# A change to a kernel

A Trainium2 kernel in Tile. Each change is traced through the code before it is run; then its result is given, and at the end why.

## The inputs

From the reference program:

~~~python
kernel_name = 'mk_prb_d1_jaxref_r2_1632b0'
~~~

The reference program's inputs, by name, type and shape:

~~~text
L0_attn_x: float32 [8, 1024, 512]
L0_attn_wq: float32 [512, 16, 32]
L0_attn_wk: float32 [512, 16, 32]
L0_attn_wv: float32 [512, 16, 32]
L0_attn_wo: float32 [512, 512]
L0_attn_omega: float32 [128, 32]
L0_attn_ln1_g: float32 [512]
L0_attn_ln1_b: float32 [512]
L0_attn_w1: float32 [512, 2048]
L0_attn_b1: float32 [2048]
L0_attn_w2: float32 [2048, 512]
L0_attn_b2: float32 [512]
L0_attn_ln2_g: float32 [512]
L0_attn_ln2_b: float32 [512]
L0_ffn_W_r: float32 [512, 512]
L0_ffn_W_k: float32 [512, 512]
L0_ffn_W_v: float32 [512, 512]
L0_ffn_mu_r: float32 [512]
L0_ffn_mu_k: float32 [512]
~~~

## The kernel

This version passes the check below.

~~~python
import heapq
import math
from contextlib import ExitStack
from itertools import islice
import concourse.bass as bass
import concourse.tile as tile
from concourse import mybir
from concourse._compat import with_exitstack
F32 = mybir.dt.float32
F16 = mybir.dt.float16
I32 = mybir.dt.int32
AF = mybir.ActivationFunctionType
ALU = mybir.AluOpType
AX = mybir.AxisListType
PSUM = bass.MemoryType.PSUM
DRAM = bass.MemoryType.DRAM
NB, S, D = 8, 1024, 512
H, HK, M = 16, 32, 128
FF = 2048
NG = 4
BLK = 512
XO = 16
NBK = NB * S // BLK
SX = 4.0
SW = 256.0
SV = 4.0
SU = 16.0
SG = 16.0
SKA = 4.0
KSC = 32.0 ** -0.25
EPSP = 0.375
LNA = math.log(EPSP / (1e-6 * 128.0 ** 0.5))
ZSUM = 2.0 ** 8
BF16 = mybir.dt.bfloat16
QLO = ['p', 'v', 'p', 'v']
BF16 = mybir.dt.bfloat16
NU = NB * 8
KPOOL = {"v", "skk", "e2", "ekh", "ekl", "kvp0", "kvp1", "kvp2", "kvp3", "kvb0", "kvb1", "kvb2", "kvb3",
         "xt", "nbL", "mvL", "mxk", "bik", "nsqk", "kvr", "kvz", "eps"}
CPOOL = {"xb", "mx4", "xs", "df", "xm", "kr", "rsg"}
QPOOL = {"xq", "skq", "eq", "pq", "nm", "rc", "ot", "oT", "mxq", "biq", "nsqq", "zq", "epq", "w1s"}
U2_BUFS = 6
WPOOL = {"v": 4, "q": 1}
LASTF = 10
CM0 = 6
TK = 72.55
TQ = 72.6
TC = 78.8
TM = 81.6
QT = (0.68, 0.77, 0.86, 0.95)
QDT = (0.27, 0.49)
QDF = (0.45, 0.75)
QF = (0.10, 0.30, 0.52, 0.90)
@with_exitstack
def block_kernel(ctx, tc, x, wq, wk, wv, wo, om3, ln1_g, ln1_b, w1, b1, w2, b2,
                 ln2_g, ln2_b, wr, wkk, wvv, mu_r, mu_k, out):
    nc = tc.nc
    dram = ctx.enter_context(tc.tile_pool(name="dram", bufs=1, space=DRAM))
    xn_d = [dram.tile([128, D], F32, name=f"xnd{i}") for i in range(NB * 8)]
    xt_d = [dram.tile([128, 2, 4, BLK], F16, name=f"xtd{i}") for i in range(NBK)]
    w1_d = [dram.tile([128, 2, 4, 128], F16, name=f"w1d{i}") for i in range(16)]
    w2_d = [dram.tile([128, 2, 512], F16, name=f"w2d{i}") for i in range(16)]
    z_d = [dram.tile([128, NG, 2, 4, 33], F16, name=f"zd{i}") for i in range(NB)]
    ep_d = [dram.tile([128, NG, 4, 33], F32, name=f"epd{i}") for i in range(NB)]
    ff_d = [dram.tile([128, D], F32, name=f"ffd{i}") for i in range(NB * 8)]
    pmm = ctx.enter_context(tc.tile_pool(name="pmm", bufs=2, space=PSUM))
    mem = {"n": 0}
    def mmt(shape, name):
        mem["n"] += 1
        if "px" in mem and mem["n"] % 3 == 0:
            return mem["px"].tile(shape, F32, name=name, tag="mm")
        return pmm.tile(shape, F32, name=name, tag="mm")
    wp = ctx.enter_context(tc.tile_pool(name="wA", bufs=1))
    sp = ctx.enter_context(tc.tile_pool(name="spA", bufs=2))
    low = ExitStack()
    early = ExitStack()
    proj = ExitStack()
    last = ExitStack()
    qctx = ExitStack()
    mctx = ExitStack()
    pools = {}
    P = {}
    pin = {"pe": None}
    def open_k():
        pools["wk"] = early.enter_context(tc.tile_pool(name="wK", bufs=1, side="right"))
        pools["k"] = early.enter_context(tc.tile_pool(name="spK", bufs=2, side="right"))
    def open_c():
        pools["wc"] = low.enter_context(tc.tile_pool(name="wC", bufs=1))
        pools["c"] = low.enter_context(tc.tile_pool(name="spC", bufs=2))
    def open_q():
        early.close()
        pools["wq"] = qctx.enter_context(tc.tile_pool(name="wQ", bufs=1, side="right"))
        pools["q"] = qctx.enter_context(tc.tile_pool(name="spQ", bufs=2, side="right"))
    def open_m():
        low.close()
        pools["wm"] = mctx.enter_context(tc.tile_pool(name="wM", bufs=1))
        pools["m"] = mctx.enter_context(tc.tile_pool(name="spM", bufs=2))
    def open_p():
        mem["px"] = proj.enter_context(tc.tile_pool(name="pmx", bufs=1, space=PSUM))
        pac = proj.enter_context(tc.tile_pool(name="pac", bufs=1, space=PSUM))
        ppj = proj.enter_context(tc.tile_pool(name="ppj", bufs=2, space=PSUM, side="right"))
        P["pj"] = (ppj, "pj", [128, 2, 4, 128])
        P["ac"] = (pac, "ac", [128, 512])
        mem["ac"] = pst("kac", "ac")
    def after(ins, name):
        tc.add_manual_dep(
            ins, name, mybir.DependencyInfo(mybir.DependencyClass.NoSync, mybir.DependencyReason.DATA),
            reason="issue order",
        )
    def chained(key, r):
        if key in pin:
            if pin[key]:
                after(r.ins, pin[key])
            pin[key] = r.ins.name
        return r
    def mm(*a, **k):
        return chained("pe", nc.tensor.matmul(*a, **k))
    def mm3(ps, stat, mov, sel_s, sel_m):
        n = 0
        for c in range(4):
            for a, w in ((0, 0), (0, 1), (1, 0)):
                mm(ps, sel_s(stat[a], c), sel_m(mov[w], c), start=(n == 0), stop=(n == 11))
                n += 1
    def tail_banks():
        for key in ("act", "dve", "gps", "spq"):
            pin[key] = None
        proj.close()
        del mem["px"]
        pS = last.enter_context(tc.tile_pool(name="pS", bufs=2, space=PSUM, reuse_waits="tile"))
        P["pj"] = (pS, "pS", [128, 1, 4, 128])
        P["ac"] = (pS, "pS", [128, 512])
        mem["acc"] = mctx.enter_context(
            tc.tile_pool(name="pacc", bufs=4, space=PSUM, side="right", reuse_waits="tile")
        )
    def end_banks():
        last.close()
        mem["pw"] = mctx.enter_context(tc.tile_pool(name="pw", bufs=2, space=PSUM, reuse_waits="tile"))
    def st(shape, dt, name, bufs=2, tag=None):
        tag = tag or name
        pool = pools["k"] if tag in KPOOL else pools["c"] if tag in CPOOL else pools["q"] if tag in QPOOL else sp
        return pool.tile(shape, dt, name=name, tag=tag, bufs=bufs)
    def sm_(shape, dt, name, bufs=2, tag=None):
        return pools["m"].tile(shape, dt, name=name, tag=tag or name, bufs=bufs)
    def pst(name, k):
        pool, tag, shape = P[k]
        return pool.tile(shape, F32, name=name, tag=tag)
    def pac_t(name, n, pat=None, at=None, **kw):
        t = pst(name, "ac")[:, 0:n] if at is None else mem["ac"][:, at:at + n]
        return t.rearrange(pat, **kw) if pat else t
    class Pinned:
        def __init__(self, eng, key):
            self.eng, self.key = eng, key
            pin[key] = None
        def __getattr__(self, nm):
            f = getattr(self.eng, nm)
            return lambda *a, **k: chained(self.key, f(*a, **k))
    dve, act, gps, spq = (
        Pinned(nc.vector, "dve"), Pinned(nc.scalar, "act"), Pinned(nc.gpsimd, "gps"), Pinned(nc.sync, "spq")
    )
    def us(t):
        return t / 15.4
    MM3 = 2.56
    def slot_pe(j):
        q = j + 8
        o = 2 if j % 4 in (1, 2) and 0 < j < 59 else 0
        f = j < 4 * NBK
        return [(0.0, MM3 * f), (2.56, MM3 * f), (5.12, MM3 * (j > 0)), (7.68, 0.6 * (q - 1 < NU)),
                (8.28, MM3 * (q + 1 < NU)), (10.84, MM3 * f), (13.4, 0.6 * (q - 1 < NU)), (14.0, MM3 * o),
                (16.56, MM3 * f), (19.12, 0.22 * (q < NU)), (19.34, MM3 * (j > 0)), (21.9, 0.22 * (q < NU)),
                (22.12, MM3 * f), (24.68, 0.22 * (q < NU)), (24.9, MM3 * f), (27.46, 0.22 * (q < NU))]
    warps = {}
    def warp(j, t):
        while t >= 27.68:
            j, t = j + 1, t - 27.68
        if j not in warps:
            r, tab = 0.0, []
            for a, d in slot_pe(j):
                d = max(d, 0.02)
                tab.append((a, r, d))
                r += d
            warps[j] = tab, r
        tab, ln = warps[j]
        a, r, d = [e for e in tab if e[0] <= t + 1e-6][-1]
        nx = min([e[0] for e in tab if e[0] > t + 1e-6], default=27.68)
        return TM + j + (r + (t - a) / (nx - a) * d) / ln
    def Y(j, t):
        return 0 if j is None else (warp(j, t),)
    def stats(pool, t, mv, tag, bufs=2):
        bst = pool.tile([128, 6], F32, name="bst" + tag, tag="bst" + tag, bufs=bufs)
        dve.bn_stats(bst, t)
        dve.bn_aggr(mv, bst)
    def rsqrt(pool, mv, eps, tag, scale=1.0, bufs=2):
        n = mv.shape[1]
        def sm(nm):
            return pool.tile([128, n], F32, name=nm + tag, tag=nm + tag, bufs=bufs)
        v = sm("va")
        dve.tensor_scalar(v, mv[:, :, 1], eps, None, ALU.add)
        y = sm("rs")
        yi = y.bitcast(I32)
        dve.tensor_scalar(yi, v.bitcast(I32), 1, None, ALU.logical_shift_right)
        dve.tensor_scalar(yi, yi, -1, 0x5F3759DF, ALU.mult, ALU.add)
        w = sm("nw")
        dve.tensor_tensor(w, v, y, ALU.mult)
        dve.tensor_tensor(w, w, y, ALU.mult)
        dve.scalar_tensor_tensor(w, w, -10.0 / 3.0, w, ALU.add, ALU.mult)
        dve.scalar_tensor_tensor(y, w, 5.0, y, ALU.add, ALU.mult)
        kap = -3.0 * scale / 16.0
        dve.scalar_tensor_tensor(w, v, kap * 9.0 / 64.0, y, ALU.mult, ALU.mult)
        dve.tensor_tensor(w, w, y, ALU.mult)
        dve.scalar_tensor_tensor(y, w, -3.0 * kap, y, ALU.add, ALU.mult)
        return y
    def ln_stats(pool, ts, eps, tag, scale=1.0, bufs=2):
        n = len(ts)
        mv = pool.tile([128, n, 2], F32, name="mv" + tag, tag="mv" + tag, bufs=bufs)
        for i, t in enumerate(ts):
            stats(pool, t, mv[:, i, :], tag, bufs)
        y = rsqrt(pool, mv, eps, tag, scale, bufs)
        return [(mv[:, i, 0:1], y[:, i:i + 1]) for i in range(n)]
    ones16 = wp.tile([128, 128], F16)
    gps.memset(ones16, 1.0)
    zmean = wp.tile([128, 128], BF16)
    gps.memset(zmean, 1.0 / ZSUM)
    epsc = wp.tile([128, 1], F32)
    gps.memset(epsc, EPSP)
    lnac = wp.tile([128, 1], F32)
    gps.memset(lnac, LNA)
    oms = wp.tile([96, 128], F16)
    mur = wp.tile([128, 4], F32)
    muk = wp.tile([128, 4], F32)
    def consts():
        o3 = sp.tile([96, 128], F32, tag="e", bufs=4, name="o3")
        spq.dma_start(out=o3, in_=om3)
        omf = sp.tile([96, 128], F16, tag="e", bufs=4, name="omf")
        act.activation(omf, o3, AF.Copy, scale=SU)
        oml = sp.tile([96, 128], F16, tag="e", bufs=4, name="oml")
        dve.scalar_tensor_tensor(oml, o3, SU, omf, ALU.mult, ALU.subtract)
        dve.tensor_copy(oms[0:64, :], omf[0:64, :])
        dve.tensor_copy(oms[64:96, :], oml[64:96, :])
        spq.dma_start(out=mur, in_=mu_r)
        spq.dma_start(out=muk, in_=mu_k)
    W = {}
    WSRC = {"v": wv, "k": wk, "q": wq, "fk": wkk, "fr": wr, "fv": wvv, "o": wo}
    def load_w(nm):
        pool = pools["wk"] if nm in "vk" else wp if nm == "q" else pools["wq"] if nm == "o" else pools["wc"]
        wh = pool.tile([128, 4, 512], F16, name="wh" + nm)
        wl = pool.tile([128, 4, 512], F16, name="wl" + nm)
        W[nm] = (wh, wl)
        n = 4 if nm == "v" else 2
        for c0 in range(0, 4, n):
            sts = []
            for c in range(c0, c0 + n):
                t = sp.tile([128, 512], F32, name="wst", tag="e", bufs=4)
                spq.dma_start(out=t, in_=WSRC[nm][c * 128:(c + 1) * 128, :])
                sts.append(t)
            yield 0.35
            for c, t in zip(range(c0, c0 + n), sts):
                act.activation(wh[:, c, :], t, AF.Copy, scale=SW)
                if nm in WPOOL and c < WPOOL[nm]:
                    act.activation(t, t, AF.Copy, scale=SW)
                    gps.tensor_tensor(wl[:, c, :], t, wh[:, c, :], ALU.subtract)
                else:
                    dve.scalar_tensor_tensor(wl[:, c, :], t, SW, wh[:, c, :], ALU.mult, ALU.subtract)
                yield 0.1
    xblk = {}
    xbt = {}
    xst = {}
    xts = {}
    xmv = {}
    vt = {}
    stk = {}
    kst = {}
    nrm = {}
    qst = {}
    kvp = {}
    kvz = {}
    ots = {}
    zq = {}
    xq = {}
    def Lx(i):
        xt = xts[i] = st([128, D], F32, "xt", 6)
        spq.dma_start(out=xt, in_=x[i * 128:(i + 1) * 128, :])
    def Ls(i):
        n, k = divmod(i, 4)
        if k == 0:
            xmv[n] = st([128, 4, 2], F32, "mvL", 2)
        stats(pools["k"], xts[i], xmv[n][:, k, :], "L")
    def Lr(n):
        mv = xmv[n]
        y = rsqrt(pools["k"], mv, 1e-5, "L", SX)
        nb = st([128, 4], F32, "nbL", 2)
        dve.scalar_tensor_tensor(nb, mv[:, :, 0], -1.0, y, ALU.mult, ALU.mult)
        xst[n] = (nb, y)
    def Ln(b, j):
        blk = j // 4
        i = b * 8 + j
        if j % 4 == 0:
            xb = st([128, 2, 4, XO + BLK], F16, "xb", 3)
            if blk == 0:
                gps.memset(xb[:, :, :, XO - 1:XO], 0.0)
            else:
                gps.tensor_copy(
                    xb[:, :, :, XO - 1:XO], xbt[b, blk - 1][:, :, :, XO + BLK - 1:XO + BLK]
                )
            xbt[b, blk] = xb
            xblk[b, blk] = (xb[:, 0], xb[:, 1])
        xb = xbt[b, blk]
        tt = slice((j % 4) * 128 + XO, (j % 4) * 128 + XO + 128)
        xt = xts.pop(i)
        nb, rs = xst[i // 4]
        act.activation(xt, xt, AF.Identity, bias=nb[:, i % 4:i % 4 + 1], scale=rs[:, i % 4:i % 4 + 1])
        yield us(0.65)
        hl = st([128, 2, D], F16, "u2", U2_BUFS)
        act.copy(hl[:, 0, :], xt)
        yield us(0.75)
        gps.tensor_tensor(hl[:, 1, :], xt, hl[:, 0, :], ALU.subtract)
        yield us(2.6)
        spq.dma_start(
            out=xb[:, :, :, tt], in_=hl.rearrange("p z (c k) -> p (z c) k", c=4), transpose=True
        )
        spq.dma_start(out=xn_d[i], in_=xt)
    def xstore(b, blk):
        spq.dma_start(out=xt_d[b * 2 + blk], in_=xbt[b, blk][:, :, :, XO:XO + BLK])
    def V(b, j):
        xp = xblk[b, j // 4]
        tt = slice((j % 4) * 128 + XO, (j % 4) * 128 + XO + 128)
        ps = mmt([128, 512], "psv")
        mm3(ps, xp, W["v"], lambda t, c: t[:, c, tt], lambda t, c: t[:, c, :])
        p3 = ps.rearrange("p (h k) -> p h k", h=H)
        sc = SV / (SX * SW)
        yield us(2.7)
        v = st([128, H, 65], F16, "v", 7)
        vt[b, j] = v
        gps.memset(v[:, :, 32:33], 1.0)
        act.activation(v[:, :, 0:32], p3, AF.Copy, scale=sc)
        yield us(2.3)
        dve.scalar_tensor_tensor(v[:, :, 33:65], p3, sc, v[:, :, 0:32], ALU.mult, ALU.subtract)
    def Lq(b, u):
        blk = u // NG
        xq[b, blk] = st([128, 2, 4, BLK], F16, "xq", 1)
        spq.dma_start(out=xq[b, blk], in_=xt_d[b * 2 + blk])
    def Lz(b):
        z = st([128, NG, 2, 4, 33], F16, "zq", 2)
        spq.dma_start(out=z, in_=z_d[b])
        ep = st([128, NG, 4, 33], F32, "epq", 2)
        spq.dma_start(out=ep, in_=ep_d[b])
        zq[b] = (z, ep)
    def proj_a(kind, b, u, j=None):
        blk, g = divmod(u, NG)
        ps = mmt([128, 512], "psu")
        gs = slice(g * 128, (g + 1) * 128)
        if kind == "k":
            mov, tsl = xblk[b, blk], slice(XO, XO + BLK)
        else:
            t = xq[b, blk]
            mov, tsl = (t[:, 0], t[:, 1]), slice(0, BLK)
        mm3(ps, W[kind], mov, lambda t, c: t[:, c, gs], lambda t, c: t[:, c, tsl])
        sc = KSC * SU / (SX * SW)
        yield us(2.65) if kind == "k" else Y(j, 10.9)
        u2 = st([128, 2, BLK], F16, "u2", U2_BUFS)
        act.activation(u2[:, 0, :], ps, AF.Copy, scale=sc)
        yield us(1.2) if kind == "k" else Y(j, 11.6)
        dve.scalar_tensor_tensor(u2[:, 1, :], ps, sc, u2[:, 0, :], ALU.mult, ALU.subtract)
        yield us(1.2) if kind == "k" else Y(j, 12.5)
        ud = dram.tile([128, 2, BLK], F16, name="ud", tag="ud" + kind, bufs=8)
        spq.dma_start(out=ud, in_=u2)
        stk[kind, b, u] = ud
        uT = st([128, 2, 4, 128], F16, "u2", U2_BUFS)
        spq.dma_start(out=uT, in_=u2.rearrange("p z (t k) -> p (z t) k", t=4), transpose=True)
        nrm[kind, b, u] = uT
    def norm(kind, b, u, j=None):
        uT = nrm[kind, b, u]
        uu = st([128, 4, 4, 32], F32, "e", 4)
        gps.tensor_tensor(uu.rearrange("p t h k -> p t (h k)"), uT[:, 0], uT[:, 1], ALU.add)
        uu = uu.rearrange("p t h k -> p (t h) k")
        yield us(4.0) if kind == "k" else Y(j, 27.68 + 7.2)
        act.activation(uu, uu, AF.Square, scale=1.0 / SU)
        yield us(5.0) if kind == "k" else Y(j, 27.68 + 9.6)
        sq = st([128, 16], F32, "sq")
        dve.tensor_reduce(sq, uu, AX.X, ALU.add)
        nsq = st([128, 16], F32, "nsq" + kind, 3)
        if kind == "k":
            yield us(1.2)
            act.activation(nsq, sq, AF.Identity, scale=-0.5, bias=lnac)
        else:
            dve.tensor_scalar(nsq, sq, -0.5, LNA, ALU.mult, ALU.add)
        nrm[kind, b, u] = nsq
    def proj_l(kind, b, u):
        ud = stk[kind, b, u]
        sk = st([96, 4, BLK], F16, "sk" + kind, 2)
        for r, z in ((0, 0), (32, 1), (64, 0)):
            spq.dma_start(
                out=sk[r:r + 32, :, :], in_=ud[:, z, :].rearrange("(j k) t -> k j t", j=4)
            )
        stk[kind, b, u] = sk
    def KB(b, u, p):
        sk, nsq = stk["k", b, u], nrm["k", b, u]
        e = st([128, 2, 4, 128], F32, "e2", 2)
        pj = pst("pj", "pj")
        for w in range(2):
            for h in range(4):
                mm(
                    pj[:, w, h, :], sk[:, h, (p * 2 + w) * 128:(p * 2 + w + 1) * 128], oms, start=True, stop=True
                )
        yield us(1.0)
        mx = st([128, 8], F32, "mxk", 4)
        dve.tensor_reduce(mx, pj.rearrange("p w h m -> p (w h) m"), AX.X, ALU.max)
        yield us(1.3)
        bi = st([128, 8], F32, "bik", 4)
        dve.scalar_tensor_tensor(bi, mx, -1.0 / (SU * SU), nsq[:, p * 8:p * 8 + 8], ALU.mult, ALU.add)
        yield us(1.5 if p == 0 else 4.4)
        for w in range(2):
            for h in range(4):
                act.activation(
                    e[:, w, h, :], pj[:, w, h, :], AF.Exp, bias=bi[:, w * 4 + h:w * 4 + h + 1],
                    scale=1.0 / (SU * SU),
                )
            yield us(1.45)
        eh = st([128, 2, 4, 128], F16, "ekh", 3)
        el = st([128, 2, 4, 128], F16, "ekl", 3)
        act.activation(eh, e, AF.Identity, bias=epsc)
        yield us(5.5)
        dve.scalar_tensor_tensor(el, e, EPSP, eh, ALU.add, ALU.subtract)
        kst[b, u, p] = (eh, el)
    def KC(b, u):
        blk, g = divmod(u, NG)
        ac = pac_t("ackv", 260, "p (h k) -> p h k", at=0, h=4)
        for t in range(4):
            eh, el = kst[b, u, t // 2]
            v = vt[b, blk * 4 + t]
            for h in range(4):
                hh = g * 4 + h
                mm(
                    ac[:, h, :], eh[:, t % 2, h, :], v[:, hh, :], start=(t == 0 and h == 0), stop=False,
                    skip_group_check=True,
                )
                mm(
                    ac[:, h, 0:33], el[:, t % 2, h, :], v[:, hh, 0:33], start=False,
                    stop=(t == 3 and h == 3), skip_group_check=True,
                )
        yield us(2.5)
        if blk == 0:
            kp = st([128, 4, 65], F32, f"kvp{g}", 1)
            dve.tensor_copy(kp, ac)
            kvp[b, g] = kp
        else:
            kt = kvp[b, g]
            dve.tensor_tensor(kt, kt, ac, ALU.add)
        if blk:
            zb = st([128, 4], BF16, f"kvb{g}", 1)
            dve.tensor_copy(zb, kt[:, :, 32:33].rearrange("p h o -> p (h o)"))
            yield us(0.9)
            gps.tensor_tensor(kt[:, :, 0:32], kt[:, :, 0:32], kt[:, :, 33:65], ALU.add)
            kvz[b, g] = (kt, zb)
    def KD(b, g):
        kt, zb = kvz[b, g]
        sm = pac_t("acs", 4, at=500)
        mm(sm, zmean, zb, start=True, stop=True)
        yield us(8.6)
        rz = st([128, 4], F32, "kvr", 2)
        dve.reciprocal(rz, sm)
        eng = gps if b < NB - 1 else dve
        if b < NB - 1:
            yield us(0.6)
        kn = kt[:, :, 0:33]
        eng.tensor_tensor(kn, kn, rz[:, :, None].to_broadcast([128, 4, 33]), ALU.mult)
        z = st([128, 2, 4, 33], F16, "kvz", 2)
        eng.tensor_copy(z[:, 0], kn)
        eng.tensor_tensor(z[:, 1], kn, z[:, 0], ALU.subtract)
        kvz[b, g] = z
    def KE(b, g):
        z = kvz[b, g]
        sm = pac_t("acs", 132, "p (h k) -> p h k", at=320, h=4)
        mm(sm, ones16, z[:, 0], start=True, stop=False)
        mm(sm, ones16, z[:, 1], start=False, stop=True)
        yield us(1.3)
        ep = st([128, 4, 33], F32, "eps", 2)
        act.activation(ep, sm, AF.Copy, scale=EPSP)
        yield us(2.5)
        spq.dma_start(out=z_d[b][:, g], in_=z)
        spq.dma_start(out=ep_d[b][:, g], in_=ep)
    mixd = {}
    kact = {}
    rr = {}
    def mix(bk, p, m0, m1):
        def to(share):
            return (m0 + share * (m1 - m0),)
        b, blk = divmod(bk, 2)
        hh, ll = xblk[b, blk]
        mixd.setdefault(bk, {})
        xm = {nm: st([128, 2, BLK], F32, "xm", 2) for nm in "kr"}
        o = XO - 1
        for w in range(2):
            c = p * 2 + w
            xs = st([128, BLK + 1], F32, "xs", 1)
            gps.tensor_tensor(xs, hh[:, c, o:o + BLK + 1], ll[:, c, o:o + BLK + 1], ALU.add)
            yield to(0.07 + 0.36 * w)
            df = st([128, BLK], F32, "df", 1)
            gps.tensor_tensor(df, xs[:, 1:BLK + 1], xs[:, 0:BLK], ALU.subtract)
            for nm, mu, f in (("k", muk, 0.21), ("r", mur, 0.28)):
                yield to(f + 0.36 * w)
                dve.scalar_tensor_tensor(
                    xm[nm][:, w], df, mu[:, c:c + 1], xs[:, 0:BLK], ALU.mult, ALU.add
                )
            yield to(0.36 + 0.36 * w)
        cs = slice(p * 2, p * 2 + 2)
        for nm, f in (("k", 0.81), ("r", 0.97)):
            if p == 0:
                mixd[bk][nm] = st([128, 2, 4, BLK], F16, "mx4", 4)
            m = mixd[bk][nm]
            act.copy(m[:, 0, cs, :], xm[nm])
            yield to(f)
            dve.tensor_tensor(m[:, 1, cs, :], xm[nm], m[:, 0, cs, :], ALU.subtract)
            yield to(f + 0.03)
    def ffn_k(bk, d):
        if d == 0:
            kact[bk] = st([128, 2, 4, BLK], F16, "kx4", 4, "mx4")
        k4 = kact[bk]
        m = mixd[bk]["k"]
        ps = mmt([128, BLK], "psk")
        ds = slice(d * 128, (d + 1) * 128)
        mm3(ps, W["fk"], (m[:, 0], m[:, 1]), lambda t, c: t[:, c, ds], lambda t, c: t[:, c, :])
        yield us(3.2)
        kr = st([128, BLK], F32, "kr", 2)
        act.activation(kr, ps, AF.Relu, scale=SKA ** 0.5 / (SX * SW))
        yield us(0.8)
        act.activation(kr, kr, AF.Square)
        yield us(0.8)
        act.copy(k4[:, 0, d, :], kr)
        yield us(0.8)
        gps.tensor_tensor(k4[:, 1, d, :], kr, k4[:, 0, d, :], ALU.subtract)
    def ffn_r(bk, t):
        m = mixd[bk]["r"]
        ps = mmt([128, 512], "psr")
        tt = slice(t * 128, (t + 1) * 128)
        mm3(ps, (m[:, 0], m[:, 1]), W["fr"], lambda a, c: a[:, c, tt], lambda a, c: a[:, c, :])
        yield us(3.2)
        r = st([128, 512], F32, "rsg", 2)
        act.activation(r, ps, AF.Tanh, scale=0.5 / (SX * SW))
        rr[bk, t] = r
    def ffn_o(bk, t):
        k4 = kact[bk]
        ps = mmt([128, 512], "psf")
        tt = slice(t * 128, (t + 1) * 128)
        mm3(ps, (k4[:, 0], k4[:, 1]), W["fv"], lambda a, c: a[:, c, tt], lambda a, c: a[:, c, :])
        yield us(3.2)
        r = rr[bk, t]
        dve.scalar_tensor_tensor(r, r, 1.0, ps, ALU.add, ALU.mult)
        yield us(4.2)
        spq.dma_start(out=ff_d[bk * 4 + t], in_=r)
    def QB(b, u, t, j=None):
        if t == 0:
            qst[b, u] = []
        p = (19.12, 21.9, 24.68, 27.46)[t]
        sk, nsq = stk["q", b, u], nrm["q", b, u]
        e = st([128, 4, 128], F32, "e", 4)
        pj = pst("pj", "pj")[:, 0]
        for h in range(4):
            mm(pj[:, h, :], sk[:, h, t * 128:(t + 1) * 128], oms, start=True, stop=True)
        yield Y(j, p + 0.3)
        mx = st([128, 4], F32, "mxq", 4)
        dve.tensor_reduce(mx, pj, AX.X, ALU.max)
        yield Y(j, p + 1.05)
        bi = st([128, 4], F32, "biq", 4)
        dve.scalar_tensor_tensor(bi, mx, -1.0 / (SU * SU), nsq[:, t * 4:t * 4 + 4], ALU.mult, ALU.add)
        yield Y(j, p + 1.3)
        for h in range(4):
            act.activation(e[:, h, :], pj[:, h, :], AF.Exp, bias=bi[:, h:h + 1], scale=1.0 / (SU * SU))
        eq = st([128, 2, 4, 128], F16, "eq", 3)
        act.copy(eq[:, 0], e)
        yield Y(j, p + (3.9 if t == 0 else 3.1))
        eng = dve if QLO[t] == "v" else gps
        eng.tensor_tensor(eq[:, 1], e, eq[:, 0], ALU.subtract)
        yield Y(j, p + (5.3 if t == 0 else 4.2))
        pq = st([128, 2, 4, 128], F16, "pq", 4)
        spq.dma_start(out=pq, in_=eq.rearrange("p z h m -> p (z h) m"), transpose=True)
        qst[b, u].append(pq)
    def QD(b, u, p, j=None):
        blk, g = divmod(u, NG)
        zt, et = zq[b]
        z, ep = zt[:, g], et[:, g]
        if p == 0:
            ots[b, u] = st([128, 4, 128], F32, "ot", 2)
        ot = ots[b, u]
        ac = pac_t("acn", 264, "p (w h k) -> p w h k", w=2, h=4)
        for w in range(2):
            pq = qst[b, u][p * 2 + w]
            for h in range(4):
                for a, c in ((0, 0), (0, 1), (1, 0)):
                    mm(
                        ac[:, w, h, :], pq[:, a, h, :], z[:, c, h, :], start=(a + c == 0), stop=(a == 1),
                        skip_group_check=True,
                    )
        yield Y(j, (8.4, 14.05)[p])
        nm = st([128, 2, 4, 33], F32, "nm", 2)
        dve.tensor_tensor(
            nm.rearrange("p w h k -> p w (h k)"),
            ac.rearrange("p w h k -> p w (h k)"),
            ep.rearrange("p h k -> p (h k)")[:, None, :].to_broadcast([128, 2, 132]),
            ALU.add,
        )
        rc = st([128, 8], F32, "rc", 3)
        dve.reciprocal(rc, nm[:, :, :, 32:33].rearrange("p w h o -> p (w h o)"))
        dve.tensor_tensor(
            ot[:, p * 2:p * 2 + 2, :].rearrange("p w (h k) -> p (w h) k", h=4),
            nm[:, :, :, 0:32].rearrange("p w h k -> p (w h) k"),
            rc[:, :, None].to_broadcast([128, 8, 32]),
            ALU.mult,
        )
    def QE(b, u, j=None):
        ot = ots[b, u]
        o2 = st([128, 2, 4, 128], F16, "u2", U2_BUFS)
        act.copy(o2[:, 0], ot)
        yield Y(j, 16.5)
        gps.tensor_tensor(o2[:, 1], ot, o2[:, 0], ALU.subtract)
        yield Y(j, 18.0)
        oT = st([128, 2, 4, 128], F16, "oT", 6)
        spq.dma_start(out=oT, in_=o2.rearrange("p z t k -> p (z t) k"), transpose=True)
        ots[b, u] = (oT[:, 0], oT[:, 1])
    x1T = {}
    x1s = {}
    gel = {}
    accs = {}
    w1t = {}
    cst = {}
    w2t = {}
    def bvec(src, name):
        t = pools["wm"].tile([128, D], F32, name=name, tag=name, bufs=1)
        spq.dma_start(out=t, in_=src[None, :].to_broadcast([128, D]))
        cst[name] = t
    def mlp_consts():
        bvec(ln1_g, "g1")
        bvec(ln1_b, "be1")
        b1t = cst["b1"] = pools["wm"].tile([128, 16], F32, name="b1t")
        spq.dma_start(out=b1t, in_=b1)
        bvec(b2, "bb2")
        w2t[0] = pools["wm"].tile([128, 16, 512], F16, name="w2h")
        w2t[1] = pools["wm"].tile([128, 16, 512], F16, name="w2l")
    def split_mlp(k):
        fc = k // 2
        stg = st([128, 512], F32, "e", 4)
        if k % 2 == 0:
            src = w1[:, fc * 128:(fc + 1) * 128].rearrange("(c p) k -> p c k", p=128)
            dst = w1_d[fc].rearrange("p z c k -> p z (c k)")
            spq.dma_start(out=stg.rearrange("p (c k) -> p c k", c=4), in_=src)
        else:
            dst = w2_d[fc]
            spq.dma_start(out=stg, in_=w2[fc * 128:(fc + 1) * 128, :])
        yield us(4.5)
        hl = st([128, 2, 512], F16, "u2", U2_BUFS)
        act.activation(hl[:, 0], stg, AF.Copy, scale=SW)
        yield us(0.8)
        act.activation(stg, stg, AF.Copy, scale=SW)
        yield us(0.8)
        gps.tensor_tensor(hl[:, 1], stg, hl[:, 0], ALU.subtract)
        yield us(4.0)
        spq.dma_start(out=dst, in_=hl)
    def get_w1(n, fc):
        t = w1t[n, fc] = st([128, 2, 4, 128], F16, "w1s", 4)
        spq.dma_start(out=t, in_=w1_d[fc])
    def load_w2(fc):
        for z in range(2):
            spq.dma_start(out=w2t[z][:, fc, :], in_=w2_d[fc][:, z])
    XSC = SV * SW
    xns = {}
    def Ln2(i):
        xns[i] = sm_([128, D], F32, "xn", 2)
        spq.dma_start(out=xns[i], in_=xn_d[i])
    def O(n, t, tev=None):
        b, blk = divmod(n, 2)
        i = n * 4 + t
        xn = xns.pop(i)
        ps = mmt([128, 512], "pso")
        o4 = [[ots[b, blk * 4 + c][z] for c in range(4)] for z in range(2)]
        mm3(ps, o4, W["o"], lambda a, c: a[c][:, t, :], lambda t, c: t[:, c, :])
        yield 0 if tev is None else (tev,)
        x1 = sm_([128, D], F32, "x1", 11)
        dve.scalar_tensor_tensor(x1, xn, XSC / SX, ps, ALU.mult, ALU.add)
        x1s.setdefault(n, []).append(x1)
    def bstat(key, n, t):
        k = t % 2 if key == "P" else t
        if k == 0:
            xmv[key, n] = pools["m"].tile(
                [128, 2 if key == "P" else 4, 2], F32, name="mv" + key, tag="mv" + key, bufs=2
            )
        stats(pools["m"], x1s[n][t] if key == "P" else fins[n, t], xmv[key, n][:, k, :], key)
    def rstat(key, n, t0):
        mv = xmv[key, n]
        y = rsqrt(pools["m"], mv, 1e-6 * (XSC * XSC if key == "P" else 1.0), key, bufs=2)
        for k in range(mv.shape[1]):
            ms[key, n, t0 + k] = (mv[:, k, 0:1], y[:, k:k + 1])
    ms = {}
    def pre(n, t, ts=None):
        def at_(k):
            return 0 if ts is None else (ts[k],)
        if t == 0:
            x1T[n] = sm_([128, 2, 4, BLK], F16, "x1b", 2)
        tt = slice(t * 128, (t + 1) * 128)
        x1 = x1s[n][t]
        mean, rs = ms["P", n, t]
        dve.scalar_tensor_tensor(x1, x1, mean, cst["g1"], ALU.subtract, ALU.mult)
        yield at_(0)
        dve.scalar_tensor_tensor(x1, x1, rs, cst["be1"], ALU.mult, ALU.add)
        yield at_(1)
        hl = st([128, 2, D], F16, "u2", U2_BUFS)
        act.activation(hl[:, 0, :], x1, AF.Copy, scale=SX)
        yield at_(2)
        dve.scalar_tensor_tensor(hl[:, 1, :], x1, SX, hl[:, 0, :], ALU.mult, ALU.subtract)
        yield at_(3)
        spq.dma_start(
            out=x1T[n][:, :, :, tt], in_=hl.rearrange("p z (c k) -> p (z c) k", c=4), transpose=True
        )
        gps.tensor_tensor(x1, x1, cst["bb2"], ALU.add)
    def mlp1(n, fc):
        j, k = 4 * n + fc // 4, fc % 4
        if "pw" in mem and fc % 2:
            ps = mem["pw"].tile([128, BLK], F32, name="psw1", tag="w1")
        else:
            ps = mmt([128, BLK], "psw0")
        w, xt = w1t[n, fc], x1T[n]
        mm3(ps, (w[:, 0], w[:, 1]), (xt[:, 0], xt[:, 1]), lambda a, c: a[:, c, :], lambda a, c: a[:, c, :])
        yield Y(j, (2.7, 5.3, 13.5, 19.2)[k])
        g = sm_([128, BLK], F32, "g", 2)
        act.activation(g, ps, AF.Gelu, scale=1.0 / (SX * SW), bias=cst["b1"][:, fc:fc + 1])
        yield Y(j, (4.2, 6.0, 15.2, 23.2)[k])
        if n == NBK - 1 and fc >= LASTF:
            gg = st([128, 2, BLK], F16, "gg", 6, "oT")
        else:
            gg = sm_([128, 2, BLK], F16, "gg", 5)
        dve.tensor_scalar(gg[:, 0], g, SG, None, ALU.mult)
        dve.scalar_tensor_tensor(gg[:, 1], g, SG, gg[:, 0], ALU.mult, ALU.subtract)
        gel[n, fc] = gg
    def mlp2(n, fc, ts=range(4)):
        gg = gel[n, fc]
        for t in ts:
            if fc == 0:
                accs[n, t] = mem["acc"].tile([128, 512], F32, name="acc", tag="acc")
            a = accs[n, t]
            tt = slice(t * 128, (t + 1) * 128)
            mm(a, gg[:, 0, tt], w2t[0][:, fc, :], start=(fc == 0), stop=False)
            mm(a, gg[:, 0, tt], w2t[1][:, fc, :], start=False, stop=False)
            mm(a, gg[:, 1, tt], w2t[0][:, fc, :], start=False, stop=(fc == 15))
    fins = {}
    def fin_a(n, t):
        y = x1s[n][t]
        dve.scalar_tensor_tensor(y, accs[n, t], 1.0 / (SG * SW), y, ALU.mult, ALU.add)
        fins[n, t] = y
    def fin_s(n, t):
        (ms["F", n, t],) = ln_stats(pools["m"], [fins[n, t]], 1e-6, "G", bufs=2)
    def fin_b(n, t, ts):
        y = fins[n, t]
        i = n * 4 + t
        f = sm_([128, 512], F32, "xf", 3)
        spq.dma_start(out=f, in_=ff_d[i])
        xi = sm_([128, 512], F32, "xf", 3)
        spq.dma_start(out=xi, in_=x[i * 128:(i + 1) * 128, :])
        yield (ts[0],)
        gps.tensor_tensor(xi, xi, cst["be2"], ALU.add)
        yield (ts[1],)
        dve.scalar_tensor_tensor(xi, f, 0.5 / (SKA * SW), xi, ALU.mult, ALU.add)
        yield (ts[2],)
        mean, rs = ms["F", n, t]
        dve.scalar_tensor_tensor(y, y, mean, cst["g2"], ALU.subtract, ALU.mult)
        yield (ts[3],)
        dve.scalar_tensor_tensor(y, y, rs, xi, ALU.mult, ALU.add)
        yield (ts[4],)
        spq.dma_start(out=out[i * 128:(i + 1) * 128, :], in_=y)
    ev = []
    def at(tau, f, *a):
        ev.append((tau, len(ev), f, a))
    def unpin():
        for key in ("act", "dve", "gps", "spq"):
            pin.pop(key, None)
    def final(n):
        bvec(ln2_g, "g2")
        bvec(ln2_b, "be2")
    open_k()
    open_c()
    open_p()
    at(-8.0, load_w, "v")
    at(-3.2, load_w, "k")
    at(-3.6, consts)
    for nm, tau in (("fk", 1.6), ("fr", 3.2), ("fv", 4.8)):
        at(tau, load_w, nm)
    for i in range(NU):
        b, u = divmod(i, 8)
        at(i - 5 + us(0.5) if i > 5 else -9, Lx, i)
        at(i - 4 + us(4.9) if i > 3 else -7, Ls, i)
        if u % 4 == 0:
            at(i - 1 + us(7.3) if i else -6, Lr, i // 4)
        at(i + us(5.6) if i > 3 else -5 + 0.1 * i, Ln, b, u)
        if u % 4 == 3:
            at(i + 1.5, xstore, b, u // 4)
        at(i + 3 + us(9.45), V, b, u)
        at(i + 4 + us(2.56), proj_a, "k", b, u)
        at(i + 4 + us(10.6), proj_l, "k", b, u)
        at(i + 4 + us(12.6), norm, "k", b, u)
        at(i + 5 + us(9.0), KB, b, u, 0)
        at(i + 5 + us(14.56), KB, b, u, 1)
        at(i + 7 + us(7.7), KC, b, u)
        if u >= 4:
            at(i + 8 + us(2.53), KD, b, u - 4)
            at(i + 9 + us(7.65 if b < NB - 1 else 2.6), KE, b, u - 4)
    GR = [("k", 0), ("k", 1), ("k", 2), ("k", 3), ("r", 0), ("r", 1), ("o", 0), ("o", 1), ("r", 2),
          ("r", 3), ("o", 2), ("o", 3)]
    spots = [c + us(o) for c in range(CM0, CM0 + 72) for o in (0.0, 5.12, 12.0)]
    spots = [t for k, t in enumerate(spots) if k % 9 != 8]
    for bk in range(NBK):
        for k, (nm, a) in enumerate(GR):
            tau = spots[bk * 12 + k]
            if k == 0:
                m0 = max(4 * bk + 3.95, tau - 4.5)
                m1 = max((m0 + tau - 0.3) / 2, tau - 2.4)
                at(m0, mix, bk, 0, m0, m1)
                at(m1, mix, bk, 1, m1, tau - 0.3)
            at(tau, {"k": ffn_k, "r": ffn_r, "o": ffn_o}[nm], bk, a)
    for k in range(32):
        at(12.3 + 1.5 * k, split_mlp, k)
    at(TK, unpin)
    at(TK, open_q)
    at(TQ - 4.95, load_w, "q")
    at(TQ + 2.05, load_w, "o")
    for i in range(NU):
        b, u = divmod(i, 8)
        s, j = TQ + i, i - 9
        if j < 0:
            e = 0.45 if i else 0
            if u % NG == 0:
                at(s + 0.30 - e, Lq, b, u)
            at(s + 0.31 - e, proj_a, "q", b, u)
            at(s + 0.32 - e, proj_l, "q", b, u)
            at(s + 0.96 - e, norm, "q", b, u)
        else:
            if u % NG == 0:
                at(warp(j - 1, 11.0) if j else s - 0.4, Lq, b, u)
            at(warp(j, 8.28), proj_a, "q", b, u, j)
            at(warp(j, 15.6), proj_l, "q", b, u)
            at(warp(j, 18.0), norm, "q", b, u, j)
        if u == 0:
            at(s + 1.05, Lz, b)
        for t in range(4):
            if j + 1 < 0:
                at(s + 1 + QF[t], QB, b, u, t)
            else:
                at(warp(j + 1, (19.12, 21.9, 24.68, 27.46)[t]), QB, b, u, t, j + 1)
        for p in range(2):
            if j + 2 < 0:
                at(s + 2 + QDF[p], QD, b, u, p)
            else:
                at(warp(j + 2, (7.68, 13.4)[p]), QD, b, u, p, j + 2)
        if j + 2 < 0:
            at(s + 2.80, QE, b, u)
        else:
            at(warp(j + 2, 15.4), QE, b, u, j + 2)
    at(TC, open_m)
    at(TC, mlp_consts)
    at(TM - 0.05, tail_banks)
    at(warp(4 * NBK - 5, 0.0) - 0.001, end_banks)
    at(warp(3, 0.0), final, 0)
    for n in range(NBK):
        for t in range(4):
            if n == 0:
                tau = TQ + 6.5 + 0.3 * (t // 2) + 0.01 * (t % 2)
                at(tau - 0.001, Ln2, t)
                at(tau, O, n, t)
                at(TQ + 7.2 + 0.02 * t, bstat, "P", n, t)
                if t % 2:
                    at(TQ + 7.21 + 0.02 * t, rstat, "P", n, t - 1)
                at(TQ + 7.3 + 0.15 * t, pre, n, t)
            else:
                j = 4 * n - 3 + t // 2
                w = t % 2
                at(warp(j, 6.0 + 0.3 * w), Ln2, n * 4 + t)
                at(warp(j, 14.0 + 1.28 * w), O, n, t, warp(j, 15.33 + 1.26 * w))
        j = 4 * n
        if n:
            at(warp(j - 3, 16.0), bstat, "P", n, 0)
            at(warp(j - 3, 17.4), bstat, "P", n, 1)
            at(warp(j - 2, 7.2), rstat, "P", n, 0)
            at(warp(j - 2, 10.4), pre, n, 0, [warp(j - 2, t) for t in (12.4, 14.3, 15.7, 17.5)])
            at(warp(j - 2, 13.1), pre, n, 1, [warp(j - 2, t) for t in (15.9, 16.8, 18.3, 19.3)])
            at(warp(j - 2, 17.6), bstat, "P", n, 2)
            at(warp(j - 2, 20.4), bstat, "P", n, 3)
            at(warp(j - 1, 1.2), rstat, "P", n, 2)
            at(warp(j - 1, 3.4), pre, n, 2, [warp(j - 1, t) for t in (7.0, 7.1, 12.7, 13.3)])
            at(warp(j - 1, 10.4), pre, n, 3, [warp(j - 1, t) for t in (12.1, 12.2, 16.4, 17.6)])
        for fc in range(16):
            s = j + fc // 4
            k = fc % 4
            tau = warp(s, (0.0, 2.56, 10.84, 16.56)[k])
            if n == 0:
                at(tau - 1.0 if fc > 3 else TM - 5.0 + fc, get_w1, n, fc)
                at(tau - 0.8, load_w2, fc)
            else:
                at(warp(s - 1, (2.9, 5.4, 13.8, 19.4)[k]), get_w1, n, fc)
            at(tau, mlp1, n, fc)
            if n == NBK - 1 and fc >= LASTF:
                continue
            at(warp(s, 22.12) if k == 0 else warp(s, 24.9) if k == 1 else warp(s + 1, (5.12, 19.34)[k - 2]),
               mlp2, n, fc)
        if n < NBK - 1:
            for t in range(4):
                at(warp(j + 4, 20.2 + 0.65 * t), fin_a, n, t)
                at(warp(j + 5, (1.3, 7.2, 10.5, 12.7)[t]), bstat, "F", n, t)
            at(warp(j + 5, 20.4), rstat, "F", n, 0)
            for t, c in enumerate((
                (18.0, 24.6, 26.6, 28.9, 29.7, 30.6),
                (30.0, 43.0, 48.2, 49.0, 55.36 + 24.4, 55.36 + 25.5),
                (10.0, 18.0, 20.4, 26.0, 26.7, 28.0),
                (25.6, 27.7, 28.9, 34.9, 38.1, 39.2),
            )):
                w = [min(warp(j + (5, 5, 7, 7)[t], v), TM + 4 * NBK - 0.01 + 0.001 * k) for k, v in enumerate(c)]
                at(w[0], fin_b, n, t, w[1:])
        else:
            for t in range(4):
                e = TM + 4 * n + 4.0 + 0.1 * t
                for fc in range(LASTF, 16):
                    at(e, mlp2, n, fc, (t,))
                at(e, fin_a, n, t)
                at(e, fin_s, n, t)
                at(e, fin_b, n, t, (e,) * 5)
    todo = [(tau, k, f, a) for tau, k, f, a in ev]
    heapq.heapify(todo)
    seq = len(ev)
    while todo:
        tau, k, f, a = heapq.heappop(todo)
        g = f(*a) if callable(f) else f
        if g is not None:
            d = next(g, None)
            if d is not None:
                heapq.heappush(todo, (d[0] if isinstance(d, tuple) else tau + d, seq, g, ()))
                seq += 1
    last.close()
    mctx.close()
    qctx.close()
_INS = [
    "x", "wq", "wk", "wv", "wo", "om3", "ln1_g", "ln1_b", "w1", "b1", "w2", "b2",
    "ln2_g", "ln2_b", "wr", "wkk", "wvv", "mu_r", "mu_k",
]
def kernel(**inputs):
    import numpy as np
    import concourse.bacc as bacc
    from concourse.bass_utils import run_bass_kernel_spmd
    a = {k: np.asarray(v) for k, v in inputs.items()}
    A = lambda n: a["L0_attn_" + n]
    Fn = lambda n: a["L0_ffn_" + n]
    data = {
        "x": A("x").reshape(NB * S, D),
        "wq": A("wq").reshape(D, D),
        "wk": A("wk").reshape(D, D),
        "wv": A("wv").reshape(D, D),
        "wo": A("wo"),
        "om3": np.concatenate([A("omega").T] * 3, axis=0),
        "ln1_g": A("ln1_g"),
        "ln1_b": A("ln1_b"),
        "w1": A("w1"),
        "b1": A("b1").reshape(16, 128).T,
        "w2": A("w2"),
        "b2": A("b2"),
        "ln2_g": A("ln2_g"),
        "ln2_b": A("ln2_b"),
        "wr": Fn("W_r").T,
        "wkk": Fn("W_k").T,
        "wvv": Fn("W_v").T,
        "mu_r": Fn("mu_r").reshape(4, 128).T,
        "mu_k": Fn("mu_k").reshape(4, 128).T,
    }
    nc = bacc.Bacc("TRN2", target_bir_lowering=False, num_devices=1)
    arrays, args = {}, []
    for name in _INS:
        v = np.ascontiguousarray(data[name])
        arrays[f"in_{name}"] = v
        args.append(
            nc.dram_tensor(f"in_{name}", v.shape, mybir.dt.from_np(v.dtype), kind="ExternalInput").ap()
        )
    args.append(nc.dram_tensor("out_0", (NB * S, D), F32, kind="ExternalOutput").ap())
    with tile.TileContext(nc, schedule_with_timeline_sim=True) as tc:
        block_kernel(tc, *args)
    r = run_bass_kernel_spmd(nc, [arrays], core_ids=[0])
    return r.results[0]["out_0"].reshape(NB, S, D)
~~~

## The check

Each version is built for the chip and then run in the instruction-level simulator with its race detector on. The run must end, and the outputs must be finite and agree with the reference within bounds. A version can fail by a data race, a semaphore race, a deadlock, NaN or inf, wrong values, a read of memory that it has not written, or a refusal by the build. The simulator fills memory that was never written with NaN and refuses most reads of bytes that still belong to an earlier tile. Tile gives a tile its slot at its first write; tiles of one tag take their slots in the order in which the code first writes them, while other ready work may be reordered; a deadlock over slots is found when the kernel is built.

## Change 1, to the kernel above

~~~diff
--- before.py
+++ after.py
@@ -492,6 +492,7 @@
         for w in range(2):
             c = p * 2 + w
             xs = st([128, BLK + 1], F32, "xs", 1)
+            print("XS", bk, p, w, str(xs)[:90])
             gps.tensor_tensor(xs, hh[:, c, o:o + BLK + 1], ll[:, c, o:o + BLK + 1], ALU.add)
             yield to(0.07 + 0.36 * w)
             df = st([128, BLK], F32, "df", 1)
@@ -802,16 +803,21 @@
             at(i + 9 + us(7.65 if b < NB - 1 else 2.6), KE, b, u - 4)
     GR = [("k", 0), ("k", 1), ("k", 2), ("k", 3), ("r", 0), ("r", 1), ("o", 0), ("o", 1), ("r", 2),
           ("r", 3), ("o", 2), ("o", 3)]
-    spots = [c + us(o) for c in range(CM0, CM0 + 72) for o in (0.0, 5.12, 12.0)]
-    spots = [t for k, t in enumerate(spots) if k % 9 != 8]
+    wide = [TQ + c + o for c in range(6) for o in (0.0, 0.15, 0.35, 0.5, 0.65, 0.8)]
+    wide = [t for t in wide if t < TC - 0.6]
+    spots = [c + us(o) for c in range(CM0, 62) for o in (0.0, 5.12, 12.0)]
+    spots = [spots[k * len(spots) // 144] for k in range(144)]
+    n = 48 - len(wide) - 5
+    spots += [c + us(12.0) for c in range(62, 67)] + [67 + 5.5 * k / n for k in range(n)] + wide
     for bk in range(NBK):
         for k, (nm, a) in enumerate(GR):
             tau = spots[bk * 12 + k]
             if k == 0:
-                m0 = max(4 * bk + 3.95, tau - 4.5)
-                m1 = max((m0 + tau - 0.3) / 2, tau - 2.4)
+                end = {12: 61.3, 14: 74.0}.get(bk, tau)
+                m0 = max(4 * bk + 3.95, end - (2.1 if bk == 15 else 4.5))
+                m1 = max((m0 + end - 0.3) / 2, end - 2.4)
                 at(m0, mix, bk, 0, m0, m1)
-                at(m1, mix, bk, 1, m1, tau - 0.3)
+                at(m1, mix, bk, 1, m1, end - 0.3)
             at(tau, {"k": ffn_k, "r": ffn_r, "o": ffn_o}[nm], bk, a)
     for k in range(32):
         at(12.3 + 1.5 * k, split_mlp, k)
~~~

### Trace

1. Hunks in order.
- Hunk 1 (`mix`): a `print` of `xs` after its `tile()` call. It issues no instruction.
- Hunk 2 (`spots`): new issue times for all 192 `ffn_k/ffn_r/ffn_o` calls, and new `m0`, `m1`, `end` for `mix`. Touched through order only: tags `xs` (1 slot), `df` (1), `xm` (2), `mx4` (4, shared with `kx4`), `xb` (3), `kr` (2), `rsg` (2), and the `mm` banks.

2. The print comes before the first write, so it only formats a handle. Nothing on an engine changes.

3. Count of spots. `wide`: c=0..4 gives 30 values. For c=5, the values 77.6, 77.75, 77.95, 78.1 lie below TC-0.6=78.2, giving 4, so 34 in all. `n` = 48-34-5 = 9. `range(6, 62)` times 3 gives 168, sampled to 144. The total is 144+5+9+34 = 192, and `spots[bk*12+k]` reaches 191. No index error. `n` is rebound by later loops, so its reuse is harmless.

4. Mix times. For bk 0..11 the first spot is sample 14*bk.
- bk 0: tau 6.0, m0 = 3.95.
- bk 1: sample 14, c=10, offset 12.0, tau 10.78.
- bk 2: tau 15.33, m0 10.83. bk 1's mix ends at 10.48, so there is no overlap.
- bk 11: sample 154, tau 57.33, m0 52.83, m1 54.93, end 57.03.
- bk 12: end 61.3, m0 56.8, m1 58.9, last step 61.0.
- bk 13: `spots[156]` is 67+5.5*7/9 = 71.278, m0 66.778, m1 68.878, last step 70.978.
- bk 14: end 74.0, m0 69.5, m1 71.6, last step 73.7.
- bk 15: tau 76.25, m0 = 76.25-2.1 = 74.15, m1 = 75.05, last step 75.95.

5. Is `xb` (3 slots) still read in time? `xb` of bk+3 is first written at 4(bk+3)+us(5.6). For bk 11, the last `xs` read is at 54.93+0.36*2.1 = 55.69, against 56.36 for bk 14's tile. For bk 12 it is 58.9+0.76 = 59.66, against 60.36 for bk 15's. Blocks 13..15 have no successor, and `low.close()` at TC=78.8 comes after 75.95. The reads stay ahead, so this tag is settled for these blocks.

6. Do two mixes overlap? Blocks 11 and 12 overlap in time (56.8 < 57.03). Block 11, p=1 last uses `xs` and `df` at share 0.64, time 56.28, before 56.8. Its `xm` is last read at share 0.97, time 56.97, while block 12 first writes `xm` at 56.8+0.21*2.1 = 57.24. That overlap is harmless.

7. Blocks 13 and 14 overlap from 69.5 to 70.98. Each half spans 2.1. The relevant issue order is:
- 13 p1 w0: `xs` 68.878, `df` 69.025, k product 69.319, r product 69.466.
- 14 p0 w0: `xs` 69.500.
- 13 p1 w1: `xs` 69.634.
- 14 p0 w0: `df` 69.647 (reads 14's `xs`), products 69.941 and 70.088.
- 13 p1 w1: `df` 69.781, products 70.075 and 70.222.
Tag `xs` has one slot (`"xs", 1`).

8. Can block 13's w1 `xs` get the slot? First writes of one tag follow code order, so 14's `xs` takes the slot at 69.500 and 13's w1 `xs` must wait for its release. That release depends on every reader of 14's tile: `gps.tensor_tensor(df, xs[:, 1:BLK + 1], xs[:, 0:BLK], ...)` at 69.647 and two `dve.scalar_tensor_tensor` after it.
`gps` is a `Pinned` engine: `chained` adds a dependency from each instruction to the one before, and `unpin` comes only at TK=72.55. So 14's `df` is ordered after 13's w1 `xs` write, which waits for 14's `df`. This is a cycle.

9. Would it clear if the gps chain were not there? 14's `xs` is also read by the products that write `xm[nm][:, w]`. Tag `xm` has 2 slots, both held by 13 p1's k and r tiles, first written at 69.319 and 69.466. 14's `xm` tiles need those released, and release needs 13 w1's products, which need 13's w1 `xs`, which needs 14's `xs` freed, which needs 14's products. The circle closes through slots alone, so no reordering by the scheduler escapes it.

10. The `mx4` tag in the same stretch. First writes: 13k about 68.29, 13r about 68.54, 14k 69.5+0.72*2.1 = 71.01, 14r 71.26, then `kx4` of block 13 at 71.278+us(4.8) = 71.59. Five tiles meet four slots. Block 13's k tile is read by `ffn_k` up to d=3 at 72.75, while the `kx4` copy, early on the pinned act chain, needs that slot. Later PSUM evacuations on act queue behind it. This is a likely second blockage of the same kind, and it need not be decided.

11. Other places. Each `ffn_k` comes after its block's mix: block 15's mix ends at 75.95 and `ffn_k` starts at 76.25. Block 12's first spot 62.78 follows 61.0, and block 14's 74.25 follows 73.7. `W["fk"]`, `W["fr"]`, `W["fv"]` are loaded from 1.6, 3.2 and 4.8, ahead of use. The last `ffn_o` is issued at 78.1, its store due 7.4 us (0.48) later at 78.58, before `open_m` at 78.8. No operand, shape or engine changes, so no operand rule is newly at stake.

12. Weighing. The certain fault is the cycle over the single `xs` slot between block 13's second half and block 14's first half, confirmed independently through `xm`. The `mx4` pressure is second and later. Slot deadlocks are found when the kernel is built, ahead of any value, NaN or race result. The forecast is a deadlock reported in scheduling.

Verdict before the run: it deadlocks (chance of passing: 3 in 100).

### Result

The version deadlocked.

~~~text
DeadlockException: Deadlock detected!
Tile xs_13626 (needed by I-13627, InstTensorTensor from kernel.py::156) is waiting for a slot of tag 'xs' (without tag= or offset=, a tile's tag is its name) of pool 'spC' (bufs=1); all of that tag's slots are held by xs_13621.
If the tiles on a line above must be live at the same time, raise bufs= for their tag or give some of them another tag.
  line 982, in kernel: with tile.TileContext(nc, schedule_with_timeline_sim=True) as tc:
~~~

## Trying a fix

Step 8 found this fault: holder `xs_13621` fits block 14's first `xs`, and waiting `xs_13626`, written by `I-13627` on `gps`, fits block 13's second-half `xs`, with bufs=1. Block 14's mix must start after 70.978, and its r `mx4` after 72.75, curing step 10 too.

~~~diff
--- before.py
+++ after.py
@@ -814,6 +814,6 @@
             tau = spots[bk * 12 + k]
             if k == 0:
-                end = {12: 61.3, 14: 74.0}.get(bk, tau)
-                m0 = max(4 * bk + 3.95, end - (2.1 if bk == 15 else 4.5))
+                end = {12: 61.3, 14: 74.2}.get(bk, tau)
+                m0 = max(4 * bk + 3.95, end - (2.1 if bk >= 14 else 4.5))
                 m1 = max((m0 + end - 0.3) / 2, end - 2.4)
                 at(m0, mix, bk, 0, m0, m1)
~~~

Block 14's mix now runs from 72.1 to 73.9: after block 13's, before block 15's at 74.15 and its first `ffn_k` at 74.25. Its `mx4` tiles start at 72.748 and 72.856; block 13's k tile is last read at 72.75, so at most four are live. The 192 spots and the space stay as they were. The remaining risk is a PSUM bank or `rsg` slot among the dense `wide` spots, where margins are small; a pass is likely. Chance of passing: 82 in 100.

The patched version passed the check.

The run confirms that separating the mixes of blocks 13 and 14 cures the deadlock; the patched version was not run on a chip. It gives up their overlap. "must start after 70.978" and "after 72.75" are too strong: step 6 lets mixes overlap harmlessly when the earlier one is done with `xs` and `df` (here at 70.222) before the later starts, and has last read `xm` (here at 70.915) before the later first writes it; no run shows 72.75 to be needed. The separate worth of the `mx4` timing is unproven. The message names the tag and the two tiles but not their blocks; that `xs_13621` is block 14's and `xs_13626` block 13's rests on the trace.

## Why change 1 failed

The rule is that first writes of a tag follow code order, from the check's text. With one slot, a generator that writes the tag between two writes of another makes the other wait for all its readers; the `chained` dependency then puts such a reader behind the blocked write.

In the first kernel spacing protected the mixes: first spots are at least 4.33 apart, and each mix spans 4.2 or less and ends 0.3 before its first spot.

On a chip. The build stops while the instructions are being ordered, so no program exists and nothing reaches a chip.

The trace in hindsight. Step 8 decided it, after step 7's interleaving. Step 9's second closure through `xm` follows from the code; no run separates it.

False: step 5, "the last `xs` read is at 54.93+0.36*2.1 = 55.69". That is the last read of `xb`; `xs` is last read at share 0.64, 56.28, as step 6 has it. The `xb` conclusion stands. Also false: step 4, "bk 2: tau 15.33, m0 10.83". The `max(4 * bk + 3.95, ...)` gives m0 = 11.95; that there is no overlap with block 1 stands. Step 1's "new issue times for all 192" is too broad: the first six spots keep their times.

Step 10's "likely second blockage" was never tested alone. The patched version writes block 13's `kx4` tile at 71.59, before block 14's `mx4` tiles at 72.748 and 72.856, so its passing does not show whether the older order would have blocked.

To carry over. When issue times of interleaved generators are changed by hand, compare, for every shared tag whose slots can run out, the later one's first write with the last use of the tile whose slot it needs. With a one-slot tag, one overlap in which the later generator writes the tag between two writes of the earlier can close a cycle, through a pinned engine's order or, as in step 9, through the slots of another tag.
